# A change to a kernel

A Trainium2 kernel in Tile for eight cores. Each change is traced through the code before it is run; then its result is given, and at the end why.

## The inputs

From the reference program:

~~~python
kernel_name = 'mk_conv_preact_d2_conv_nhwc768_r2_c73782'
~~~

The reference program's inputs, by name, type and shape, before any split over the cores:

~~~text
x: bfloat16 [2, 48, 48, 384]
L0_conv_registers: bfloat16 [16, 384]
L0_conv_qkv_w: bfloat16 [1152, 384]
L0_conv_qkv_b: bfloat16 [1152]
L0_conv_out_w: bfloat16 [384, 384]
L0_conv_out_b: bfloat16 [384]
L1_conv_qkv_w: bfloat16 [1152, 384]
L1_conv_qkv_b: bfloat16 [1152]
L1_conv_proj_w: bfloat16 [384, 384]
L1_conv_proj_b: bfloat16 [384]
L1_conv_rel_pos_h: bfloat16 [63, 32]
L1_conv_rel_pos_w: bfloat16 [63, 32]
~~~

## The kernel

This version passes the check below. Parts that the changes do not touch are left out, as marked.

~~~python
import contextlib
import numpy as np
import ml_dtypes
from concourse import bass, mybir
BF = mybir.dt.bfloat16
F32 = mybir.dt.float32
I32 = mybir.dt.int32
ALU = mybir.AluOpType
AF = mybir.ActivationFunctionType
AX = mybir.AxisListType
C = 384
NH = 12
TOK = 576
NTOK = 2304
BR, BC = 4, 16
NBLK = 9
NK = 236
KT = 118
SCALE = float(1.0 / np.sqrt(32.0))
# ... lines 20 to 41 left out
        for bi, (qr, qc, kr, kc) in enumerate(_blocks()):
# ... lines 43 to 64 left out
HEADROOM = 70.0
TINY = 1e-35
LOST = 1e-30
PAIRS = [(0, 1), (2, 3), (4, 5), (6, 7), (8, 9), (10, 11)]
ALLC = [list(range(8))]
def kernel(tc, ins, outs):
    nc = tc.nc
    consts = {
        "onehot": nc.inline_tensor(_onehot_np(), name="c_onehot"),
        "mask": nc.inline_tensor(_mask_np(), name="c_mask"),
        "group": nc.inline_tensor(_group_np(), name="c_group"),
        "ident": nc.inline_tensor(_blockones_np(), name="c_ident"),
    }
    pid = nc.partition_id()
    with tc.sbuf_pool(name="flags", bufs=1) as fp:
# ... lines 80 to 82 left out
        with tc.If(flag > 0):
            _forward(tc, ins, outs, consts, pid, None, True)
def _forward(tc, ins, outs, consts, pid, bad, slow):
    nc = tc.nc
    blocks = _blocks()
# ... lines 88 to 93 stand in the diff
        r0 = l0.enter_context(tc.sbuf_pool(name="r0", bufs=3))
        ps0 = l0.enter_context(tc.tile_pool(name="ps0", bufs=2, space=bass.MemoryType.PSUM))
# ... lines 96 to 98 left out
        def ps_m():
            return pools["p"].tile([128, 512], F32, name="M", tag="M", bufs=4 if pools["p"] is ps0 else 1)
        idb = per.tile([128, 256], BF, name="idb")
        nc.sync.dma_start(out=idb[:], in_=consts["ident"][:, :])
# ... lines 103 to 108 stand in the diff
            return kaug[h][:].rearrange("p (t c) -> p t c", t=6)
        xin = stage(7)[0:96]
        w0raw, w1raw = [stage(11), stage(10)], [stage(9), stage(8)]
        xh0 = p0.tile([72, 2, C], BF, name="xh0")
        xh1 = p0.tile([72, 2, C], BF, name="xh1")
# ... lines 114 to 116 left out
        nc.sync.dma_start(
            out=xh0[:],
            in_=xf[bass.ds(((pid + 7) & 7) * TOK + 432, 144), :].rearrange("(t p) c -> p t c", p=72),
        )
        nc.sync.dma_start(
            out=xh1[:],
            in_=xf[bass.ds(((pid + 1) & 7) * TOK, 144), :].rearrange("(t p) c -> p t c", p=72),
# ... lines 124 to 133 stand in the diff
        nc.sync.dma_start(out=regs[:], in_=ins["L0_conv_registers"][:, :])
        braw = p0.tile([24, 128], BF, name="braw")
# ... lines 136 to 140 left out
        mask = p0.tile([KT, NBLK, 128], BF, name="mask")
        nc.sync.dma_start(
            out=mask[:], in_=consts["mask"][bass.ds((pid & 3) * KT, KT), :].rearrange("p (a b) -> p a b", a=NBLK)
        )
        rph = p0.tile([63, 2, 4, 32], BF, name="rph")
# ... lines 146 to 151 stand in the diff
        sxb = [
            sxa[:, 0:512].bitcast(BF),
# ... lines 154 to 156 left out
        for kt in range(3):
            cs = slice(kt * 128, kt * 128 + 128)
            for t in range(6):
                nc.tensor.transpose(sxb[kt][:, 144 + 96 * t : 240 + 96 * t], xin[:, t, cs], ident[:96, :96])
        for kt in range(3):
            cs = slice(kt * 128, kt * 128 + 128)
# ... lines 163 to 180 stand in the diff
            y = pool.tile(shape, F32, name="y" + tag)
            t = pool.tile(shape, F32, name="t" + tag)
            nc.vector.tensor_scalar(
                y[:].bitcast(I32), v[:].bitcast(I32), -0.5, 1597463007.0, ALU.mult, ALU.add
            )
            for _ in range(3):
                nc.vector.tensor_tensor(t[:], y[:], y[:], ALU.mult)
                nc.vector.tensor_tensor(t[:], t[:], v[:], ALU.mult)
# ... lines 189 to 194 stand in the diff
                tot[:], allst[:, bass.ds(pid & 4, 4), 0:6].rearrange("p r f -> p f r"), AX.X, ALU.add
            )
            g = ps_m()
            for kt in range(3):
                nc.tensor.matmul(
                    g[0:32, 0:2], gall[:, 32 * kt : 32 * kt + 32], tot[:, 2 * kt : 2 * kt + 2],
                    start=kt == 0, stop=kt == 2,
# ... lines 202 to 207 stand in the diff
                    start=True, stop=True,
# ... lines 209 to 226 stand in the diff
            )
            cc.wait_inc(cc.sems[0], inc, acquire=[st0[:]])
        for kt in range(3):
            nc.scalar.copy(xraw[:, kt, :], sxb[kt][:, 0:864])
        def load_wt(raw, dst, engs, kts=range(3)):
            for kt in kts:
                s = ps_s2()
                sb = s[:].bitcast(BF)
# ... lines 235 to 239 left out
        w0 = p0.tile([128, 3, 1536], BF, name="w0")
        load_wt(w0raw, w0, [nc.scalar.copy, nc.vector.tensor_copy, nc.scalar.copy])
        bias = per.tile([128, 24], F32, name="bias")
        bcol = per.tile([128, 24], BF, name="bcol")
        m = ps_m()
        mb = m[:].bitcast(BF)
# ... lines 246 to 282 stand in the diff
        def gather(dst, src, bi, eng):
            _, _, kr, kc = blocks[bi]
            for kt in range(3):
                s = src[:, kt, 0:864].rearrange("p (r c) -> p r c", c=48)[:, kr : kr + 10, kc : kc + 22]
                eng.tensor_copy(dst[:, kt, 0:220].rearrange("p (r c) -> p r c", c=22), s)
            eng.tensor_copy(dst[:, :, 220:236], src[:, :, 864:880])
        for hg in range(3):
# ... lines 290 to 313 left out
            nc.scalar.activation(
# ... lines 315 to 317 left out
                bias=bias[:, hg : hg + 1],
            )
# ... lines 320 to 327 stand in the diff
            prod[:],
            amx[:, 0, :].unsqueeze(2).to_broadcast([128, 3, 4]),
            gall[:, 480:484].unsqueeze(1).to_broadcast([128, 3, 4]),
            ALU.mult,
        )
# ... lines 333 to 349 stand in the diff
            return q[:, qr : qr + 4, qc : qc + 16]
        def l0_scores(bi, kblk):
            ps = []
            for jj in range(2):
                s = ps_s2()
                s3 = s[:].rearrange("p (a b) -> p a b", a=2)
                for hg in range(3):
                    for t in range(2):
                        for j2 in range(2):
                            j = 2 * jj + j2
                            nc.tensor.matmul(
                                s3[:KT, j2, (hg * 2 + t) * 64 : (hg * 2 + t + 1) * 64],
                                kblk[32 * j : 32 * j + 32, hg, t * KT : t * KT + KT],
                                q_of(j, hg, bi),
# ... lines 364 to 370 stand in the diff
                nc.vector.tensor_tensor(pv, pv, mk, ALU.mult)
                ps.append(p)
            return ps
        def l0_scores_slow(bi, kblk):
            m = ps_m()
            mb = m[:].bitcast(BF)
            for t in range(2):
                nc.tensor.transpose(mb[0:64, t * 128 : t * 128 + KT], mask[:, bi, t * 64 : t * 64 + 64], ident[:KT, :KT])
            neg = r0.tile([64, NK], F32, name="negs", bufs=1)
            nc.vector.tensor_scalar(
                neg[:].rearrange("p (t k) -> p t k", t=2),
# ... lines 382 to 388 stand in the diff
                    P = slice(32 * j, 32 * j + 32)
                    nc.vector.tensor_copy(qc[P, :].rearrange("p (r c) -> p r c", c=16), q_of(j, hg, bi))
                    m = ps_m()
                    nc.tensor.matmul(m[0:64, 0:NK], qc[P, :], kblk[32 * j : 32 * j + 32, hg, :], start=True, stop=True)
                    sm = r0.tile([64, NK], F32, name="sms", bufs=2)
# ... lines 394 to 405 left out
        def l0_v(vs, t, xblk):
            m = ps_m()
            for kt in range(3):
                nc.tensor.matmul(
                    m[:KT, 0:C],
                    xblk[:, kt, t * KT : t * KT + KT],
                    w0[:, kt, 768:1152],
# ... lines 413 to 433 stand in the diff
                rc[:n, :], ov[:, :, 32], TINY, 3e38, ALU.max, ALU.min, accum_out=min0[:n, ip : ip + 1]
            )
            nc.vector.reciprocal(rc[:n, :], rc[:n, :])
            on = r0.tile([128, C], BF, name="on0")
            nc.vector.tensor_tensor(
                on[:n, :].rearrange("p (h e) -> p h e", e=32),
                ov[:, :, 0:32],
                rc[:n, :].unsqueeze(2).to_broadcast([n, NH, 32]),
                ALU.mult,
            )
            return on
        def l0_out(bis, on):
            n = 64 * len(bis)
            m = ps_m()
            mb = m[:].bitcast(BF)
            for kt in range(3):
                nc.tensor.transpose(mb[:, kt * 128 : kt * 128 + n], on[:n, kt * 128 : kt * 128 + 128], ident[:n, :n])
            ot_ = r0.tile([128, 3, 128], BF, name="oT0")
            nc.vector.tensor_copy(ot_[:, :, 0:n], mb[:, 0:384].rearrange("p (a b) -> p a b", a=3)[:, :, 0:n])
            m = ps_m()
            for ot in range(3):
                for kt in range(3):
                    nc.tensor.matmul(
                        m[:, ot * 128 : ot * 128 + n],
# ... lines 458 to 488 stand in the diff
                nc.tensor.transpose(
                    mb[:, n * 64 : n * 64 + 63], rph[:, n, :, :].rearrange("p a b -> p (a b)"), ident[:63, :63]
                )
            mr = mb[:, 0:128].rearrange("p (a b) -> p a b", a=2)
            nc.vector.tensor_copy(rev[:, :, 0:63], mr[:, :, 0:63])
            for n in range(2):
                r = rev[:, n, 0:63]
                ap = bass.AP(r.tensor, r.offset + 62, [list(r.ap[0]), [-1, 63]])
                nc.vector.tensor_copy(ext[:, n, 32:95], ap)
# ... lines 498 to 513 stand in the diff
            for n in range(2):
                nc.tensor.matmul(m[:, 64 * n : 64 * n + 63], bones, rq[:, n, 0:63], start=True, stop=True)
            nc.vector.tensor_reduce(
                relb[:], m[:, 0:128].rearrange("p (a b) -> p a b", a=2)[:, :, 0:63], AX.X, ALU.max
            )
        def l1_consts_ab(j):
            P = slice(32 * j, 32 * j + 32)
# ... lines 521 to 523 left out
            def last(s, n, w):
                return bass.AP(s.tensor, s.offset + 47, [list(s.ap[0]), [1, n], [0, w]])
            eng = nc.gpsimd
            hs, ws = exh[P, :], ext[P, 1, :]
            eng.tensor_copy(ab[P, 0:12, 32 * j : 32 * j + 32], ident[P, P].unsqueeze(1).to_broadcast([32, 12, 32]))
            eng.tensor_tensor(ab[P, 0:12, a : a + 32], win(hs, 12, 0, 32), last(hs, 12, 32), ALU.subtract)
# ... lines 530 to 582 stand in the diff
        pools["p"] = st.enter_context(tc.tile_pool(name="pp", bufs=1, space=bass.MemoryType.PSUM))
        def ps_s():
            return pools["p"].tile([128, 1536], F32, name="S", tag="S", bufs=2)
        def ps_o():
            return pools["p"].tile([128, 512], F32, name="O", tag="O")
        rs, nb = group_norm(st1, p1, "1", 1e-5)
        xq = p1.tile([128, 3, TOK], BF, name="xq")
# ... lines 590 to 609 stand in the diff
            s = ps_s()
# ... lines 611 to 619 left out
            nc.scalar.activation(
                qT[:, hg, :].rearrange("p (a b) -> p a b", a=2), halves(s), AF.Identity,
                scale=SCALE, bias=bq[:, hg : hg + 1],
            )
        v1 = p1.tile([128, 18, 6, 96], BF, name="v1")
# ... lines 625 to 628 left out
        def q_norm():
            nc.vector.tensor_tensor(xq[:], qT[:], qT[:], ALU.mult)
            for hg in range(3):
                s = ps_s()
                for hh in range(2):
                    nc.tensor.matmul(
                        s[:, hh * 512 : hh * 512 + 288], bones, xq[:, hg, hh * 288 : hh * 288 + 288],
# ... lines 636 to 642 stand in the diff
            for b0 in range(0, w, 512):
                b1 = min(w, b0 + 512)
                for kt in range(3):
                    nc.tensor.matmul(
                        ps[:, b0:b1],
                        w1[:, kt, C + hg * 128 : C + hg * 128 + 128],
                        xkf[:, kt, c0 + b0 : c0 + b1],
                        start=kt == 0,
                        stop=kt == 2,
                    )
            if on_act:
                nc.scalar.activation(kst[:, hg, c0:c1], ps[:, 0:w], AF.Identity, bias=bias[:, 15 + hg : 16 + hg])
            else:
                nc.vector.tensor_scalar(kst[:, hg, c0:c1], ps[:, 0:w], bias[:, 15 + hg : 16 + hg], None, ALU.add)
        def k_norm(hg, i, c0, c1, ps):
            w = c1 - c0
            sq = r1.tile([128, 1536], BF, name="p1t", tag="p1t", bufs=4)
            nc.vector.tensor_tensor(sq[:, 0:w], kst[:, hg, c0:c1], kst[:, hg, c0:c1], ALU.mult)
            for b0 in range(0, w, 512):
                b1 = min(w, b0 + 512)
                nc.tensor.matmul(ps[:, b0:b1], bones, sq[:, b0:b1], start=True, stop=True)
            nc.vector.tensor_reduce(km[:, hg, i : i + 1], ps[:, 0:w], AX.X, ALU.max)
        def k_shift(hg, n):
            v = p1.tile([128, 3], F32, name=f"v2{hg}")
            nc.vector.tensor_reduce(v[:, 0:1], km[:, hg, 0:n], AX.X, ALU.max)
            nc.vector.tensor_scalar(v[:, 1:3], relb[:], 4.0, None, ALU.mult)
            nc.vector.tensor_scalar(v[:], v[:], 1e-30, None, ALU.max)
            y = rsqrt(v, p1, f"k{hg}", [128, 3])
            nc.vector.tensor_tensor(v[:], v[:], y[:], ALU.mult)
            nc.vector.tensor_reduce(y[:, 0:1], v[:], AX.X, ALU.add)
            nc.vector.tensor_scalar(y[:, 0:1], y[:, 0:1], -1.02, None, ALU.mult)
            nc.vector.tensor_scalar(crow[:, hg, :], qn[:, hg, :], y[:, 0:1], HEADROOM, ALU.mult, ALU.add)
        def k_dma(hg):
            for j in range(4):
                P = slice(32 * j, 32 * j + 32)
                nc.sync.dma_start(out=kaug[4 * hg + j][P, :], in_=kst[P, hg, :])
        def c_dma(hg):
# ... lines 680 to 697 stand in the diff
            o4 = [b.rearrange("p (k r c) -> p k r c", k=3, r=12) for b in banks]
            Ps = [slice(32 * j, 32 * j + 32) for j in range(4)]
            q4 = [
                qT[P, :, :].rearrange("p k (r c) -> p k r c", c=48)[:, :, :, 12 * cq : 12 * cq + 12] for P in Ps
# ... lines 702 to 707 left out
            for cl in range(12):
                qw = 12 * cq + cl
                for j in range(4):
                    nc.tensor.matmul(
                        o4[j][:, :, :, cl], ab[Ps[j], 12 + 47 - qw, :], q4[j][:, :, :, cl],
                        start=False, stop=cl == 11,
# ... lines 714 to 722 stand in the diff
        k_dma(0)
        q_norm()
        for i, (c0, c1) in enumerate(CH):
            k_norm(0, i, c0, c1, ps_s())
        k_shift(0, 2)
# ... lines 728 to 753 stand in the diff
            tiles = []
            for ip, (h0, h1) in enumerate(PAIRS):
                units = [(tt, h) for tt in range(18) for h in (h0, h1)]
                for u0 in range(0, len(units), per_tile):
                    tiles.append((ip, units[u0 : u0 + per_tile]))
            os_, ps = {}, {}
            def spot(i):
                return (i // per_bank) * 512 + (i % per_bank) * n
# ... lines 762 to 769 stand in the diff
                            s[:, spot(i) : spot(i) + n],
                            kaug[h][:, tt * 128 : tt * 128 + 128],
                            qaug[:, h, q0 : q0 + n],
# ... lines 773 to 777 left out
                    p = r1.tile([128, 1536], BF, name="p1t", tag="p1t", bufs=4)
                    nc.scalar.activation(
                        p[:].rearrange("p (a b) -> p a b", a=3)[:, 0:nb_, 0:w],
                        s[:].rearrange("p (a b) -> p a b", a=3)[:, 0:nb_, 0:w],
# ... lines 782 to 787 stand in the diff
                    if ip not in os_:
# ... lines 789 to 796 stand in the diff
                            vw(tt, h),
                            p[:, spot(i) : spot(i) + n],
                            start=tt == 0,
                            stop=tt == 17,
# ... lines 801 to 812 stand in the diff
                        slow_head(q0, t0, min(128, n - t0), h, hb, o)
                done(ip, o)
        def slow_head(q0, t0, w, h, hb, o):
            mx = r1.tile([128, 2], F32, name="mxl")
# ... lines 817 to 829 left out
            for i, (c0, c1) in enumerate(CH):
                e = r1.tile([128, 1536], BF, name="p1t", tag="p1t", bufs=4)
                nc.scalar.activation(e[:w, 0 : c1 - c0], ss[i][:w, 0 : c1 - c0], AF.Exp, bias=nm[:w, :])
                for u in range(0, (c1 - c0) // 128, 2):
# ... lines 834 to 841 left out
                    for v in range(2):
                        tt = c0 // 128 + u + v
                        nc.tensor.matmul(
                            o[hb : hb + 64, t0 : t0 + w], vw(tt, h), pt[:, v, 0:w], start=tt == 0, stop=tt == 17
# ... lines 846 to 868 stand in the diff
                m = ps_m()
                for kt in range(3):
                    nc.tensor.matmul(
                        m[:w, 0:C], oT[:, kt, t * 128 : t * 128 + w], w1[:, kt, 1152:1536], start=kt == 0, stop=False
# ... lines 873 to 890 left out
            with tc.collective(
                replica_groups=ALLC, shared_outs=[d for d, _ in parts] + [flall[:]] * last, sems=1
            ) as cc:
                inc = 0
                for d, src in parts:
                    inc += cc.remote_dma_broadcast_einops(
                        d, src, remote_sem=cc.sems[0],
                        repeat="R p k f -> S p R k f" if len(src.shape) == 3 else "R p f -> S p R f",
                    )
                if last:
                    inc += cc.remote_dma_broadcast_einops(
                        flall[:], flg[:], remote_sem=cc.sems[0], repeat="R p f -> S p (R f)"
                    )
                cc.wait_inc(cc.sems[0], inc, acquire=[d for d, _ in parts] + [flall[:]] * last)
# ... lines 905 to 917 left out
~~~

## The check

Each version is built for the chip and then run in the instruction-level simulator with its race detector on. The run must end, and the outputs must be finite and agree with the reference within bounds. A version can fail by a data race, a semaphore race, a deadlock, NaN or inf, wrong values, a read of memory that it has not written, or a refusal by the build. The simulator fills memory that was never written with NaN and refuses most reads of bytes that still belong to an earlier tile. Tile gives a tile its slot at its first write; tiles of one tag take their slots in the order in which the code first writes them, while other ready work may be reordered; a deadlock over slots is found when the kernel is built. The race detector takes semaphore waits and drains, with what follows from them, as order. Queue order serves between TensorE's matmuls and transposes, except in the row-tile case below; on another engine it does not order a compute instruction's write after an earlier compute instruction's read, whatever the distance. It also counts as data races, when nothing orders them, two engines on one PSUM bank and 32-partition quadrant, reads included; two matmuls from different row tiles of one tiling mode into one bank and quadrant; and two Pool instructions in which different Q7 cores both read or both write the same 16 partitions, the cores being counted from each operand's start partition. A wait on an engine's compute instruction covers its earlier compute instructions. Most reads of SBUF or PSUM bytes last written under another tensor's name are refused, padding included.

## Change 1, to the kernel above

~~~diff
--- before.py
+++ after.py
@@ -88,6 +88,8 @@
     xf = ins["x"][:, :, :, :].rearrange("b h w c -> (b h w) c")
     of = outs[0][:, :, :, :].rearrange("b h w c -> (b h w) c")
     with contextlib.ExitStack() as st:
+        E = mybir.EngineType
+        st.enter_context(tc.manual_schedule(engines={E.PE, E.Activation, E.DVE, E.Pool}))
         per = st.enter_context(tc.sbuf_pool(name="per", bufs=1))
         l0 = contextlib.ExitStack()
         p0 = l0.enter_context(tc.sbuf_pool(name="p0", bufs=1))
@@ -103,6 +105,7 @@
         ident = idb[:, 0:128]
         bones = idb[:, 128:256]
         every = per.tile([128, 8, 3, TOK], BF, name="every")
+        every_r = every[:]
         scr = every[:].rearrange("p a b c -> p (a b c)")
         kaug = [per.tile([128, NTOK], BF, name=f"kaug{h}") for h in range(NH)]
         def stage(h):
@@ -124,10 +127,11 @@
         )
         def load_raw(eng, qkv, out, raw):
             src = ins[qkv][:, :].rearrange("(t p) c -> p t c", p=128)
-            eng.dma_start(out=raw[0][:, 0:6, :], in_=src[:, 0:6, :])
+            eng.dma_start(out=raw[0][:, 0:3, :], in_=src[:, 0:3, :])
+            eng.dma_start(out=raw[0][:, 3:6, :], in_=src[:, 3:6, :])
             eng.dma_start(out=raw[1][:, 0:3, :], in_=src[:, 6:9, :])
             eng.dma_start(out=raw[1][:, 3:6, :], in_=ins[out][:, :].rearrange("(t p) c -> p t c", p=128))
-        load_raw(nc.scalar, "L0_conv_qkv_w", "L0_conv_out_w", w0raw)
+        load_raw(nc.sync, "L0_conv_qkv_w", "L0_conv_out_w", w0raw)
         gall = per.tile([128, 484], F32, name="gall")
         nc.sync.dma_start(out=gall[:], in_=consts["group"][:, :])
         regs = p0.tile([16, C], BF, name="regs")
@@ -146,6 +150,14 @@
         for n, k in enumerate(("L1_conv_rel_pos_h", "L1_conv_rel_pos_w")):
             for j in range(4):
                 nc.sync.dma_start(out=rph[:, n, j, :], in_=ins[k][:, :])
+        ab = per.tile([128, 60, 128], BF, name="ab")
+        ones = per.tile([1, 128], BF, name="ones")
+        onesf = p0.tile([128, 128], F32, name="onesf")
+        v0 = p0.tile([KT, 8, NH, 33], BF, name="v0")
+        nc.gpsimd.memset(ones[:], 1.0)
+        nc.gpsimd.memset(onesf[:], -1.01 * SCALE)
+        nc.gpsimd.memset(v0[:, :, :, 32:33], 1.0)
+        nc.gpsimd.memset(ab[:], 0.0)
         xraw = p0.tile([128, 3, 864], BF, name="xraw")
         sxa = ps_s2()
         sxc = ps_m()
@@ -163,18 +175,14 @@
             for t in range(2):
                 nc.tensor.transpose(sxb[kt][:, 72 * t : 72 * t + 72], xh0[:, t, cs], ident[:72, :72])
                 nc.tensor.transpose(sxb[kt][:, 720 + 72 * t : 792 + 72 * t], xh1[:, t, cs], ident[:72, :72])
-        def chan_stats(chunks, pool, tag, ncol):
-            n = len(chunks(0))
-            bs = pool.tile([128, 3, n, 6], F32, name="bs" + tag)
+        def pack_stats(bs, pool, tag, ncol):
             mv = pool.tile([128, 3, 2], F32, name="mv" + tag)
             pay = pool.tile([128, ncol], F32, name="pay" + tag)
             p3 = pay[:, 0:6].rearrange("p (a b) -> p a b", b=2)
             for kt in range(3):
-                for i, ap in enumerate(chunks(kt)):
-                    nc.vector.bn_stats(bs[:, kt, i, :], ap)
                 nc.vector.bn_aggr(mv[:, kt, :], bs[:, kt, :, :].rearrange("p a b -> p (a b)"))
+            nc.vector.tensor_tensor(p3[:, :, 1], mv[:, :, 0], mv[:, :, 0], ALU.mult)
             nc.vector.tensor_copy(p3[:, :, 0], mv[:, :, 0])
-            nc.vector.tensor_tensor(p3[:, :, 1], mv[:, :, 0], mv[:, :, 0], ALU.mult)
             nc.vector.tensor_tensor(p3[:, :, 1], p3[:, :, 1], mv[:, :, 1], ALU.add)
             return pay
         def rsqrt(v, pool, tag, shape):
@@ -189,6 +197,10 @@
                 nc.vector.tensor_scalar(t[:], t[:], -0.5, 1.5, ALU.mult, ALU.add)
                 nc.vector.tensor_tensor(y[:], y[:], t[:], ALU.mult)
             return y
+        eps_t = {}
+        for e in (1e-5, 1e-30):
+            eps_t[e] = per.tile([128, 1], F32, name=f"eps{len(eps_t)}")
+            nc.vector.memset(eps_t[e][:], e)
         def group_norm(allst, pool, tag, eps):
             tot = pool.tile([128, 6], F32, name="tot" + tag)
             nc.vector.tensor_reduce(
@@ -202,6 +214,13 @@
                 )
             g32 = pool.tile([32, 2], F32, name="g32" + tag)
             nc.vector.tensor_scalar(g32[:], g[0:32, 0:2], 0.25, None, ALU.mult)
+            m, e2 = g32[:, 0:1], g32[:, 1:2]
+            v = pool.tile([32, 2], F32, name="var" + tag)
+            nc.vector.scalar_tensor_tensor(v[:, 0:1], m, m, e2, ALU.mult, ALU.subtract)
+            nc.vector.tensor_scalar(v[:, 0:1], v[:, 0:1], 0.0, None, ALU.min)
+            nc.scalar.activation(v[:, 0:1], v[:, 0:1], AF.Sqrt, scale=-1.0, bias=eps_t[eps][0:32, :])
+            nc.vector.reciprocal(g32[:, 1:2], v[:, 0:1])
+            nc.vector.scalar_tensor_tensor(g32[:, 0:1], m, -1.0, g32[:, 1:2], ALU.mult, ALU.mult)
             for ot in range(3):
                 nc.tensor.matmul(
                     g[:, 8 + 2 * ot : 10 + 2 * ot], gall[0:32, 96 + 128 * ot : 224 + 128 * ot], g32[:],
@@ -209,18 +228,14 @@
                 )
             gs = pool.tile([128, 3, 2], F32, name="gs" + tag)
             nc.vector.tensor_copy(gs[:], g[:, 8:14].rearrange("p (a b) -> p a b", a=3))
-            m, e2 = gs[:, :, 0], gs[:, :, 1]
-            v = pool.tile([128, 3], F32, name="v" + tag)
-            nc.vector.tensor_tensor(v[:], m, m, ALU.mult)
-            nc.vector.tensor_tensor(v[:], e2, v[:], ALU.subtract)
-            nc.vector.tensor_scalar(v[:], v[:], 0.0, eps, ALU.max, ALU.add)
-            y = rsqrt(v, pool, tag, [128, 3])
-            nb = pool.tile([128, 3], F32, name="nb" + tag)
-            nc.vector.scalar_tensor_tensor(nb[:], m, -1.0, y[:], ALU.mult, ALU.mult)
-            return y, nb
+            return gs[:, :, 1], gs[:, :, 0]
         st0 = per.tile([128, 8, 6], F32, name="st0")
         st1 = per.tile([128, 8, 7], F32, name="st1")
-        pay0 = chan_stats(lambda kt: [sxb[kt][:, 144:432], sxb[kt][:, 432:720]], p0, "0", 6)
+        bs0 = p0.tile([128, 3, 2, 6], F32, name="bs0")
+        for kt in range(3):
+            for i in range(2):
+                nc.vector.bn_stats(bs0[:, kt, i, :], sxb[kt][:, 144 + 288 * i : 432 + 288 * i])
+        pay0 = pack_stats(bs0, p0, "0", 6)
         with tc.collective(replica_groups=ALLC, shared_outs=[st0[:]], sems=1) as cc:
             inc = cc.remote_dma_broadcast_einops(
                 st0[:], pay0[:], remote_sem=cc.sems[0], repeat="R p f -> S p R f"
@@ -246,37 +261,30 @@
         nc.tensor.transpose(mb[:, 0:24], braw[:], ident[:24, :24])
         nc.vector.tensor_copy(bias[:], mb[:, 0:24])
         nc.vector.tensor_copy(bcol[:], mb[:, 0:24])
-        m = ps_m()
-        for ot in range(3):
-            for kt in range(3):
-                nc.tensor.matmul(
-                    m[:, ot : ot + 1],
-                    w0[:, kt, 1152 + ot * 128 : 1280 + ot * 128],
-                    bcol[:, 6 + kt : 7 + kt],
-                    start=kt == 0,
-                    stop=kt == 2,
-                )
-        ob0 = p0.tile([128, 3], F32, name="ob0")
-        nc.vector.tensor_tensor(ob0[:], m[:, 0:3], bias[:, 9:12], ALU.add)
-        rs, nb = group_norm(st0, p0, "0", 1e-5)
         xn = p0.tile([128, 3, 880], BF, name="xn")
-        for kt in range(3):
-            nc.vector.tensor_scalar(
-                xn[:, kt, 0:864], xraw[:, kt, :], rs[:, kt : kt + 1], nb[:, kt : kt + 1], ALU.mult, ALU.add
-            )
         m = ps_m()
         mb = m[:].bitcast(BF)
         for kt in range(3):
             nc.tensor.transpose(mb[:, 16 * kt : 16 * kt + 16], regs[:, kt * 128 : kt * 128 + 128], ident[:16, :16])
         nc.vector.tensor_copy(xn[:, :, 864:880], mb[:, 0:48].rearrange("p (a b) -> p a b", a=3))
-        for r in w1raw:
-            nc.vector.tensor_copy(r[0:1, 0, 0:1], xn[0:1, 2, 0:1])
-        load_raw(nc.sync, "L1_conv_qkv_w", "L1_conv_proj_w", w1raw)
-        def load_onehot(h):
-            nc.vector.tensor_copy(kaug[h][0:1, 0:1], xn[0:1, 2, 0:1])
-            nc.sync.dma_start(out=kaug[h][:], in_=consts["onehot"][h % 4, :, :])
-        for h in (0, 1, 2, 3, 4, 5, 6, 7, 10, 11):
-            load_onehot(h)
+        def bias_row(w, bv, bo, name):
+            m = ps_m()
+            for kt in range(3):
+                nc.tensor.matmul(
+                    m[0:1, 0:C], bcol[:, bv + kt : bv + kt + 1], w[:, kt, 1152:1536], start=kt == 0, stop=False
+                )
+            for kt in range(3):
+                nc.tensor.matmul(
+                    m[0:1, kt * 128 : kt * 128 + 128], bcol[:, bo + kt : bo + kt + 1], ident[:], start=False, stop=kt == 2
+                )
+            row = per.tile([1, C], BF, name=name)
+            nc.vector.tensor_copy(row[:], m[0:1, 0:C])
+            return row
+        rs, nb = group_norm(st0, p0, "0", 1e-5)
+        for kt in range(3):
+            nc.vector.tensor_scalar(
+                xn[:, kt, 0:864], xraw[:, kt, :], rs[:, kt : kt + 1], nb[:, kt : kt + 1], ALU.mult, ALU.add
+            )
         kall = p0.tile([128, 3, 880], BF, name="kall")
         qall = p0.tile([128, 3, TOK], BF, name="qall")
         amx = p0.tile([128, 2, 3], F32, name="amx")
@@ -320,8 +328,6 @@
             nc.vector.tensor_reduce(
                 amx[:, 1, hg : hg + 1], qall[:, hg, :], AX.X, ALU.max, apply_absolute_value=True
             )
-        onesf = p0.tile([128, 128], F32, name="onesf")
-        nc.gpsimd.memset(onesf[:], 1.0)
         prod = p0.tile([128, 3, 4], F32, name="prod")
         nc.vector.tensor_tensor(amx[:, 0, :], amx[:, 0, :], amx[:, 1, :], ALU.mult)
         nc.vector.tensor_tensor(
@@ -333,17 +339,25 @@
         m = ps_m()
         nc.tensor.matmul(m[:, 0:12], onesf[:], prod[:].rearrange("p a b -> p (a b)"), start=True, stop=True)
         shift0 = p0.tile([128, 1], F32, name="shift0")
-        nc.vector.tensor_reduce(shift0[:], m[:, 0:12], AX.X, ALU.max)
-        nc.vector.tensor_scalar(shift0[:], shift0[:], -1.01 * SCALE, HEADROOM, ALU.mult, ALU.add)
-        nc.vector.tensor_scalar(shift0[:], shift0[:], 0.0, None, ALU.min)
+        nc.vector.tensor_reduce(shift0[:], m[:, 0:12], AX.X, ALU.min)
+        nc.vector.tensor_scalar(shift0[:], shift0[:], HEADROOM, None, ALU.add)
         min0 = per.tile([128, 5], F32, name="min0")
         nc.vector.memset(min0[:], 1.0)
-        v0 = p0.tile([KT, 8, NH, 33], BF, name="v0")
-        nc.gpsimd.memset(v0[:, :, :, 32:33], 1.0)
         x1 = per.tile([128, 3, TOK], BF, name="x1")
-        xb1 = p0.tile([128, 3, TOK], F32, name="xb1")
-        for kt in range(3):
-            nc.vector.tensor_scalar(xb1[:, kt, :], xraw[:, kt, 144:720], ob0[:, kt : kt + 1], None, ALU.add)
+        xsend = per.tile([128, 3, TOK], BF, name="xsend")
+        kblks = {}
+        def load_kblk(bi):
+            kblks[bi] = r0.tile([128, 3, NK], BF, name="kblk")
+            gather(kblks[bi], kall, bi, nc.vector)
+        load_kblk(0)
+        for r in w1raw:
+            nc.vector.tensor_copy(r[0:1, 0, 0:1], xn[0:1, 2, 0:1])
+        load_raw(nc.sync, "L1_conv_qkv_w", "L1_conv_proj_w", w1raw)
+        def load_onehot(h):
+            nc.vector.tensor_copy(kaug[h][0:1, 0:1], xn[0:1, 2, 0:1])
+            nc.sync.dma_start(out=kaug[h][:], in_=consts["onehot"][h % 4, :, :])
+        for h in (0, 1, 2, 3, 4, 5, 6, 7, 10, 11):
+            load_onehot(h)
         def q_of(j, hg, bi):
             qr, qc, _, _ = blocks[bi]
             q = qall[32 * j : 32 * j + 32, hg, :].rearrange("p (r c) -> p r c", c=48)
@@ -364,7 +378,7 @@
                                 start=True,
                                 stop=True,
                             )
-                p = r0.tile([KT, 2, 384], BF, name="p0t", tag="p0t", bufs=8)
+                p = r0.tile([KT, 2, 384], BF, name="p0t", tag="p0t", bufs=6)
                 nc.scalar.activation(p[:], s3[:KT, :, 0:384], AF.Exp, scale=SCALE, bias=shift0[:KT, :])
                 pv = p[:].rearrange("p a (h b) -> p (a h) b", b=128)
                 mk = mask[:, bi, :].unsqueeze(1).to_broadcast([KT, 6, 128])
@@ -382,7 +396,7 @@
                 mb[0:64, 0:256].rearrange("p (t k) -> p t k", t=2)[:, :, 0:KT],
                 1e30, -1e30, ALU.mult, ALU.add,
             )
-            ps = [r0.tile([KT, 2, 384], BF, name="p0t", tag="p0t", bufs=8) for _ in range(2)]
+            ps = [r0.tile([KT, 2, 384], BF, name="p0t", tag="p0t", bufs=6) for _ in range(2)]
             for hg in range(3):
                 for j in range(4):
                     qc = r0.tile([128, 64], BF, name="qcs", bufs=2)
@@ -413,21 +427,20 @@
                     start=kt == 0,
                     stop=kt == 2,
                 )
-            nc.scalar.copy(v0[:, 2 * vs + t, :, 0:32], m[:KT, 0:C].rearrange("p (h e) -> p h e", e=32))
-        def l0_pv(ip, bis, pss):
-            n = 64 * len(bis)
-            o = ps_m()
-            for b2, bi in enumerate(bis):
-                for h in range(NH):
-                    hg, j = h // 4, h % 4
-                    for t in range(2):
-                        nc.tensor.matmul(
-                            o[64 * b2 : 64 * b2 + 64, 33 * h : 33 * h + 33],
-                            pss[b2][j // 2][:, j % 2, (hg * 2 + t) * 64 : (hg * 2 + t + 1) * 64],
-                            v0[:, 2 * (bi % 4) + t, h, :],
-                            start=t == 0,
-                            stop=t == 1,
-                        )
+            eng = nc.vector.tensor_copy if t else nc.scalar.copy
+            eng(v0[:, 2 * vs + t, :, 0:32], m[:KT, 0:C].rearrange("p (h e) -> p h e", e=32))
+        def l0_pv(o, b2, bi, ps):
+            for h in range(NH):
+                hg, j = h // 4, h % 4
+                for t in range(2):
+                    nc.tensor.matmul(
+                        o[64 * b2 : 64 * b2 + 64, 33 * h : 33 * h + 33],
+                        ps[j // 2][:, j % 2, (hg * 2 + t) * 64 : (hg * 2 + t + 1) * 64],
+                        v0[:, 2 * (bi % 4) + t, h, :],
+                        start=t == 0,
+                        stop=t == 1,
+                    )
+        def l0_norm(o, ip, n):
             ov = o[:n, 0 : 33 * NH].rearrange("p (h e) -> p h e", e=33)
             rc = r0.tile([128, NH], F32, name="rc0")
             nc.vector.tensor_scalar(
@@ -458,31 +471,29 @@
                         w0[:, kt, 1152 + ot * 128 : 1280 + ot * 128],
                         ot_[:, kt, 0:n],
                         start=kt == 0,
-                        stop=kt == 2,
-                    )
+                        stop=False,
+                    )
+                nc.tensor.matmul(
+                    m[:, ot * 128 : ot * 128 + n], ob0[:, ot * 128 : ot * 128 + 128], ones[:, 0:n], start=False, stop=True
+                )
             for b2, bi in enumerate(bis):
                 qr, qc, _, _ = blocks[bi]
                 def blk(ap):
                     return ap.rearrange("p k (r c) -> p k r c", c=48)[:, :, qr : qr + 4, qc : qc + 16]
                 a = m[:, 0:384].rearrange("p (k n) -> p k n", k=3)[:, :, 64 * b2 : 64 * b2 + 64]
                 nc.vector.tensor_tensor(
-                    blk(x1[:]), a.rearrange("p k (r c) -> p k r c", c=16), blk(xb1[:]), ALU.add
+                    blk(x1[:]), a.rearrange("p k (r c) -> p k r c", c=16), blk(xraw[:, :, 144:720]), ALU.add
                 )
         w1 = per.tile([128, 3, 1536], BF, name="w1")
-        ob1 = per.tile([1, C], BF, name="ob1")
-        ones = per.tile([1, 128], BF, name="ones")
         ext = per.tile([128, 2, 96], BF, name="ext")
         rev = per.tile([128, 2, 64], BF, name="rev")
         exh = per.tile([128, 60], BF, name="exh")
-        ab = per.tile([128, 60, 128], BF, name="ab")
         relb = per.tile([128, 2], F32, name="relb")
         def l1_consts_a():
             load_wt(w1raw, w1, [nc.scalar.copy, nc.vector.tensor_copy, nc.scalar.copy])
             load_onehot(8)
             load_onehot(9)
         def l1_consts_t():
-            nc.gpsimd.memset(ones[:], 1.0)
-            nc.gpsimd.memset(ab[:], 0.0)
             m = ps_m()
             mb = m[:].bitcast(BF)
             for n in range(2):
@@ -498,16 +509,6 @@
                 nc.vector.tensor_copy(ext[:, n, 0:32], rev[:, n, 62:63].to_broadcast([128, 32]))
             nc.vector.tensor_copy(exh[:, 0:59], ext[:, 0, bass.ds(36 - (pid & 3) * 12, 59)])
         def l1_consts_b():
-            m = ps_m()
-            for kt in range(3):
-                nc.tensor.matmul(
-                    m[0:1, 0:C], bcol[:, 18 + kt : 19 + kt], w1[:, kt, 1152:1536], start=kt == 0, stop=False
-                )
-            for kt in range(3):
-                nc.tensor.matmul(
-                    m[0:1, kt * 128 : kt * 128 + 128], bcol[:, 21 + kt : 22 + kt], ident[:], start=False, stop=kt == 2
-                )
-            nc.vector.tensor_copy(ob1[:], m[0:1, 0:C])
             rq = p0.tile([128, 2, 64], BF, name="rq")
             nc.vector.tensor_tensor(rq[:, :, 0:63], rev[:, :, 0:63], rev[:, :, 0:63], ALU.mult)
             m = ps_m()
@@ -530,53 +531,67 @@
             eng.tensor_tensor(ab[P, 0:12, d + 2 : d + 17], win(hs, 12, 32, 15), last(hs, 12, 15), ALU.subtract)
             eng.tensor_tensor(ab[P, 12:60, b : b + 32], win(ws, 48, 0, 32), last(ws, 48, 32), ALU.subtract)
             eng.tensor_tensor(ab[P, 12:60, d + 17 : d + 32], win(ws, 48, 32, 15), last(ws, 48, 15), ALU.subtract)
-        pairs0 = [(0, 1), (2, 3), (4, 5), (6, 7), (8,)]
-        pss, ons = {}, {}
         xblks = [r0.tile([128, 3, NK], BF, name="xblk", tag="xblk", bufs=NBLK) for _ in range(NBLK)]
+        l1_consts_t()
         for bi in range(NBLK):
             gather(xblks[bi], xn, bi, nc.gpsimd)
-        l1_consts_t()
         for j in range(4):
             l1_consts_ab(j)
         with tc.collective(replica_groups=ALLC, shared_outs=[st1[:], every[:]], sems=4) as cc:
             incs = []
             def send_rows(i):
                 t = slice(192 * i, 192 * i + 192)
+                nc.vector.tensor_copy(xsend[:, i, :].rearrange("p (k t) -> p k t", k=3), x1[:, :, t])
                 incs.append(
                     cc.remote_dma_broadcast_einops(
-                        every[:, :, :, t], x1[:, :, t], remote_sem=cc.sems[i], repeat="R p k f -> S p R k f"
+                        every_r[:, :, i, :], xsend[:, i, :], remote_sem=cc.sems[i], repeat="R p f -> S p R f"
                     )
                 )
-            for step in range(len(pairs0) + 2):
-                if step < len(pairs0):
-                    bis = pairs0[step]
-                    pss[step] = []
-                    for bi in bis:
-                        kblk = r0.tile([128, 3, NK], BF, name="kblk")
-                        gather(kblk, kall, bi, nc.vector)
-                        pss[step].append((l0_scores_slow if slow else l0_scores)(bi, kblk))
-                        l0_v(bi % 4, 0, xblks[bi])
-                        l0_v(bi % 4, 1, xblks[bi])
-                if 1 <= step <= len(pairs0):
-                    ons[step - 1] = l0_pv(step - 1, pairs0[step - 1], pss[step - 1])
-                if step >= 2:
-                    l0_out(pairs0[step - 2], ons[step - 2])
-                if step == 1:
-                    l1_consts_a()
-                if step == 3:
+            bs1 = per.tile([128, 3, 3, 6], F32, name="bs1")
+            def stats_rows(i):
+                for kt in range(3):
+                    nc.vector.bn_stats(bs1[:, kt, i, :], x1[:, kt, 192 * i : 192 * i + 192])
+            pss, outs_ = {}, []
+            for bi in range(NBLK + 1):
+                if bi < NBLK:
+                    if bi + 1 < NBLK:
+                        load_kblk(bi + 1)
+                    pss[bi] = (l0_scores_slow if slow else l0_scores)(bi, kblks[bi])
+                    l0_v(bi % 4, 0, xblks[bi])
+                    l0_v(bi % 4, 1, xblks[bi])
+                if bi == 0:
+                    ob0 = bias_row(w0, 6, 9, "ob0")
+                if bi == 1:
                     l1_consts_b()
-                    send_rows(0)
-                if step == 4:
-                    send_rows(1)
-            pay1 = chan_stats(lambda kt: [x1[:, kt, 192 * i : 192 * i + 192] for i in range(3)], per, "1", 7)
+                if bi >= 1:
+                    b = bi - 1
+                    if b % 2 == 0:
+                        o = ps_m()
+                    l0_pv(o, b % 2, b, pss.pop(b))
+                    if outs_:
+                        l0_out(*outs_.pop())
+                        if b == 4:
+                            send_rows(0)
+                            stats_rows(0)
+                        if b == 6:
+                            send_rows(1)
+                            stats_rows(1)
+                    if b % 2 == 1 or b == NBLK - 1:
+                        bis = (b - 1, b) if b % 2 else (b,)
+                        outs_.append((bis, l0_norm(o, b // 2, 64 * len(bis))))
+            l0_out(*outs_.pop())
+            stats_rows(2)
+            pay1 = pack_stats(bs1, per, "1", 7)
             nc.vector.tensor_reduce(pay1[:, 6:7], min0[:], AX.X, ALU.min)
             inc1 = cc.remote_dma_broadcast_einops(
                 st1[:], pay1[:], remote_sem=cc.sems[3], repeat="R p f -> S p R f"
             )
             send_rows(2)
+            l1_consts_a()
+            ob1 = bias_row(w1, 18, 21, "ob1")
             cc.wait_inc(cc.sems[3], inc1, acquire=[st1[:]])
             for i in range(3):
-                cc.wait_inc(cc.sems[i], incs[i], acquire=[every[:, :, :, 192 * i : 192 * i + 192]])
+                cc.wait_inc(cc.sems[i], incs[i], acquire=[every_r[:, :, i, :]])
         l0.close()
         p1 = st.enter_context(tc.sbuf_pool(name="p1", bufs=1))
         r1 = st.enter_context(tc.sbuf_pool(name="r1", bufs=2))
@@ -590,20 +605,19 @@
         xk = p1.tile([128, 3, 4, TOK], BF, name="xk")
         bq = p1.tile([128, 3], F32, name="bq")
         nc.vector.tensor_scalar(bq[:], bias[:, 12:15], SCALE, None, ALU.mult)
+        ev = every[:].rearrange("p s b (k t) -> p s b k t", k=3)
         for kt in range(3):
             nc.scalar.activation(
                 xq[:, kt, :], x1[:, kt, :], AF.Identity, scale=rs[:, kt : kt + 1], bias=nb[:, kt : kt + 1]
             )
             nc.vector.tensor_scalar(
-                xk[:, kt, :, :], every[:, bass.ds(pid & 4, 4), kt, :], rs[:, kt : kt + 1], nb[:, kt : kt + 1],
-                ALU.mult, ALU.add,
+                xk[:, kt, :, :].rearrange("p s (b t) -> p s b t", b=3), ev[:, bass.ds(pid & 4, 4), :, kt, :],
+                rs[:, kt : kt + 1], nb[:, kt : kt + 1], ALU.mult, ALU.add,
             )
         xkf = xk[:].rearrange("p k r t -> p k (r t)")
         kst = scr[:, 0:6912].rearrange("p (k t) -> p k t", k=3)
         qT = p1.tile([128, 3, TOK], BF, name="qT")
         qn = p1.tile([128, 3, TOK], BF, name="qn")
-        tiny = p1.tile([128, 1], F32, name="tiny")
-        nc.vector.memset(tiny[:], 1e-30)
         def halves(s):
             return s[:].rearrange("p (a b) -> p a b", a=3)[:, 0:2, 0:288]
         for hg in range(3):
@@ -636,7 +650,7 @@
                         start=True, stop=True,
                     )
                 nc.scalar.activation(
-                    qn[:, hg, :].rearrange("p (a b) -> p a b", a=2), halves(s), AF.Sqrt, bias=tiny[:]
+                    qn[:, hg, :].rearrange("p (a b) -> p a b", a=2), halves(s), AF.Sqrt, bias=eps_t[1e-30][:]
                 )
         def k_chunk(hg, c0, c1, ps, on_act):
             w = c1 - c0
@@ -680,18 +694,21 @@
             for j in range(4):
                 d = 32 * ((j + 3) % 4)
                 nc.sync.dma_start(out=qaug[d : d + 1, 4 * hg + j, :], in_=crow[32 * j : 32 * j + 1, hg, :])
-        def v_tile(tt):
-            m = ps_m()
-            for kt in range(3):
-                nc.tensor.matmul(
-                    m[:, 0:C],
-                    xkf[:, kt, tt * 128 : tt * 128 + 128],
-                    w1[:, kt, 768:1152],
-                    start=kt == 0,
-                    stop=kt == 2,
-                )
-            vd = v1[:, tt, :, :].rearrange("p a (b e) -> p a b e", e=32)[:, :, 0:3:2, :]
-            nc.vector.tensor_copy(vd, m[:, 0:C].rearrange("p (a b e) -> p a b e", a=6, b=2))
+        def v_group(hg, t0, n, ps, evac):
+            for i in range(n):
+                tt = t0 + i
+                for kt in range(3):
+                    nc.tensor.matmul(
+                        ps[:, i * 128 : i * 128 + 128],
+                        xkf[:, kt, tt * 128 : tt * 128 + 128],
+                        w1[:, kt, 768 + hg * 128 : 896 + hg * 128],
+                        start=kt == 0,
+                        stop=kt == 2,
+                    )
+            pv = ps[:, 0 : n * 128].rearrange("p (t b e) -> p t b e", b=4, e=32)
+            for pr in range(2):
+                vd = v1[:, t0 : t0 + n, 2 * hg + pr, :].rearrange("p t (b e) -> p t b e", e=32)[:, :, 0:3:2, :]
+                evac(vd, pv[:, :, 2 * pr : 2 * pr + 2, :])
         def rel_quarter(cq):
             s, m = ps_s(), ps_m()
             banks = [s[:, 0:432], s[:, 512:944], s[:, 1024:1456], m[:, 0:432]]
@@ -714,9 +731,8 @@
                     )
             qa = qaug[:].rearrange("p (k j) (r c) -> p k j r c", j=4, c=48)
             for j in range(4):
-                for k in range(3):
-                    eng = nc.scalar.copy if j % 2 else nc.vector.tensor_copy
-                    eng(qa[:, k, j, :, 12 * cq : 12 * cq + 12], o4[j][:, k, :, :])
+                eng = nc.scalar.copy if j % 2 else nc.vector.tensor_copy
+                eng(qa[:, :, j, :, 12 * cq : 12 * cq + 12], o4[j])
         CH = ((0, 1536), (1536, 2304))
         for c0, c1 in CH:
             k_chunk(0, c0, c1, ps_s(), c0 == 0)
@@ -728,26 +744,37 @@
         for cq in range(4):
             rel_quarter(cq)
         c_dma(0)
-        def k_back(hg):
-            for i in range(5):
-                c0, c1 = 512 * i, min(NTOK, 512 * i + 512)
-                k_chunk(hg, c0, c1, ps_m(), False)
-            k_dma(hg)
-            for i in range(5):
-                c0, c1 = 512 * i, min(NTOK, 512 * i + 512)
-                k_norm(hg, i, c0, c1, ps_m())
-            k_shift(hg, 5)
-            c_dma(hg)
+        v_group(0, 0, 12, ps_s(), nc.vector.tensor_copy)
+        v_group(0, 12, 6, ps_s(), nc.scalar.copy)
+        def background(hg):
+            spans = [(i, 512 * i, min(NTOK, 512 * i + 512)) for i in range(5)]
+            jobs = [lambda c0=c0, c1=c1: k_chunk(hg, c0, c1, ps_m(), False) for _, c0, c1 in spans]
+            def first_norm():
+                k_dma(hg)
+                k_norm(hg, 0, 0, 512, ps_m())
+            jobs.append(first_norm)
+            jobs += [lambda i=i, c0=c0, c1=c1: k_norm(hg, i, c0, c1, ps_m()) for i, c0, c1 in spans[1:]]
+            def shift():
+                k_shift(hg, 5)
+                c_dma(hg)
+            jobs.append(shift)
+            jobs += [
+                lambda t0=t0: v_group(hg, t0, min(4, 18 - t0), ps_m(), nc.vector.tensor_copy) for t0 in range(0, 18, 4)
+            ]
+            return jobs
+        todo = background(1) + background(2)
         def vw(tt, h):
             return v1[:, tt, h // 2, 32 * (h % 2) : 32 * (h % 2) + 64]
         min1 = p1.tile([128, 24], F32, name="min1")
         nc.vector.memset(min1[:], 1.0)
+        rc = p1.tile([128, 448], F32, name="rc")
+        nc.vector.memset(rc[:], 1.0)
         flg = p1.tile([128, 1], F32, name="flg")
         flall = p1.tile([128, 8], F32, name="flall")
         col = [0]
         yA = scr[:, 0 : 8 * 4 * C].rearrange("p (r t c) -> p r t c", r=8, t=4)
         yB = xk[:].rearrange("p k r t -> p (k r t)")[:, 0 : 8 * C].rearrange("p (r t c) -> p r t c", r=8, t=1)
-        def heads_fast(q0, n, done, before):
+        def heads_fast(q0, n, done):
             LAG = 2
             per_bank = 512 // n
             per_tile = 3 * per_bank
@@ -762,8 +789,6 @@
             for it in range(len(tiles) + LAG):
                 if it < len(tiles):
                     ip, us = tiles[it]
-                    if it == 0 or tiles[it - 1][0] != ip:
-                        before(ip)
                     s = ps_s()
                     for i, (tt, h) in enumerate(us):
                         nc.tensor.matmul(
@@ -782,6 +807,9 @@
                         AF.Exp,
                     )
                     ps[it] = p
+                    since = it - [x[0] for x in tiles].index(ip)
+                    if todo and (ip == 0 or since < LAG or since >= LAG + 4):
+                        todo.pop(0)()
                 if it >= LAG:
                     ip, us = tiles[it - LAG]
                     h0, h1 = PAIRS[ip]
@@ -789,8 +817,6 @@
                         os_[ip] = ps_o()
                     o, p = os_[ip], ps.pop(it - LAG)
                     for i, (tt, h) in enumerate(us):
-                        if ip == 0 and h == h0 and q0 == 0:
-                            v_tile(tt)
                         hb = 0 if h == h0 else 64
                         nc.tensor.matmul(
                             o[hb : hb + 64, 0:n],
@@ -801,12 +827,10 @@
                         )
                     if us[-1] == (17, h1):
                         done(ip, o)
-        def heads_slow(q0, n, done, before):
-            if q0 == 0:
-                for tt in range(18):
-                    v_tile(tt)
+        def heads_slow(q0, n, done):
+            while todo:
+                todo.pop(0)()
             for ip, (h0, h1) in enumerate(PAIRS):
-                before(ip)
                 o = ps_o()
                 for h, hb in ((h0, 0), (h1, 64)):
                     for t0 in range(0, n, 128):
@@ -846,23 +870,23 @@
                         )
         def attend(q0, n, yall):
             oT = r1.tile([128, 3, 448], BF, name="oT1", bufs=1)
-            def before(ip):
-                if q0 == 0 and ip in (1, 3):
-                    k_back((ip + 1) // 2)
             def done(ip, o):
-                for h, ob, sb in ((PAIRS[ip][0], 0, 32), (PAIRS[ip][1], 96, 64)):
-                    rc = r1.tile([128, 448], F32, name="rc1", bufs=1)
+                hs = ((PAIRS[ip][0], 0, 32), (PAIRS[ip][1], 96, 64))
+                for h, ob, sb in hs:
                     nc.vector.tensor_scalar(
                         rc[ob : ob + 32, 0:n], o[sb : sb + 32, 0:n], TINY, 3e38, ALU.max, ALU.min,
                         accum_out=min1[ob : ob + 32, col[0] : col[0] + 1],
                     )
                     col[0] += 1
-                    nc.vector.reciprocal(rc[ob : ob + 32, 0:n], rc[ob : ob + 32, 0:n])
+                osb = r1.tile([128, 448], F32, name="osb", bufs=1)
+                nc.vector.tensor_copy(osb[:, 0:n], o[:, 0:n])
+                nc.vector.reciprocal(rc[:, 0:n], rc[:, 0:n])
+                for h, ob, _ in hs:
                     j = h % 4
                     nc.vector.tensor_tensor(
-                        oT[32 * j : 32 * j + 32, h // 4, 0:n], o[ob : ob + 32, 0:n], rc[ob : ob + 32, 0:n], ALU.mult
-                    )
-            (heads_slow if slow else heads_fast)(q0, n, done, before)
+                        oT[32 * j : 32 * j + 32, h // 4, 0:n], osb[ob : ob + 32, 0:n], rc[ob : ob + 32, 0:n], ALU.mult
+                    )
+            (heads_slow if slow else heads_fast)(q0, n, done)
             y = r1.tile([128, 4, C], BF, name="y1", bufs=1)
             tts = [(t, min(128, n - t * 128)) for t in range((n + 127) // 128)]
             for t, w in tts:
~~~

### Trace

1. Diff, in order.
- `manual_schedule` fixes PE, Activation, DVE and Pool to code order. `every_r` is added.
- `load_raw` splits one load in two, issued from sync.
- `ab`, `ones`, `onesf` and `v0` are allocated and memset early on Pool.
- `chan_stats` becomes `pack_stats`; `eps_t` is added.
- `group_norm` finishes rstd and shift on 32 rows.
- `bs0` is filled inline. `ob0` becomes a row from `bias_row`.
- `shift0` takes its sign and scale from `onesf` and loses its min with 0.
- `xb1` is removed, `xsend` added, `p0t` goes from 8 to 6 slots.
- `l0_pv` runs per block, with `l0_norm` separate. `l0_out` adds the bias by a K=1 matmul.
- The L0 loop runs per block. `every` is sent in layout [s, b, (k t)].
- `v_tile` becomes `v_group`; the `todo` list replaces `before`; `rel_quarter` evacuates whole banks.
- `done` uses a persistent `rc` and a copy `osb`.

2. Group norm. `g32` holds mean and E[x²]. `v = m*m - e2` is minus the variance, is clipped to at most 0, and Sqrt with `scale=-1.0` and the eps bias gives sqrt(var+eps). The reciprocal goes to column 1, and column 0 becomes -m·rstd. The second matmul broadcasts both, so `gs[:, :, 1]` is rs and `gs[:, :, 0]` is nb, matching `return gs[:, :, 1], gs[:, :, 0]`. Does column 1 get overwritten while still needed? E2 was consumed by the first `scalar_tensor_tensor`. Both eps tiles are memset before any call; their names are eps0 and eps1.

3. `shift0`. The matmul gives -1.01·SCALE·sum; the min over 12 columns is the most negative bound, and 70 is added. Can dropping the clamp overflow? The exponent is at most 70, so p is at most about 2.5e30; 236 keys sum to about 6e32, below 3e38. The reciprocal is about 1.7e-33, still a normal fp32. The common factor cancels in the normalisation.

4. Bias rows. `bias_row(w0, 6, 9, "ob0")` puts K=128, M=1 matmuls on m[0:1, 0:384], then adds the identity-selected bias with `start=False` on set bits. It runs at bi=0; the first `l0_out` is at b=2 (bi=3). In `l0_out`, the last matmul has K=1: lhsT [1,128], rhs `ones[:, 0:n]`. Its written bits are set by the three before it. Could this be the row-tile hazard? The K=128 matmuls take the whole array and the K=1 ones all start at row 0, so no two different row tiles of one mode meet. `ones` is memset on Pool before the loop. The residual is `xraw[:, :, 144:720]`, 576 = 12·48, matching `blk(x1[:])`.

5. L0 loop by hand. bi=0: `load_kblk(1)`, scores 0, v 0, ob0. bi=1: scores 1, v 1, `l1_consts_b`, then b=0 opens `o` and does pv. bi=2: scores 2, v 2, pv for b=1, norm, append (0,1). bi=3: b=2 opens a new `o`, then `l0_out((0,1))`. bi=5: b=4 runs `l0_out((2,3))`, so blocks 0 to 3 are done and `send_rows(0)` (blocks 0 to 2) is covered. b=6 finishes blocks 4 and 5, so row 1 is covered. At b=8 (6,7) goes out and (8,) is appended; the final `l0_out` precedes `stats_rows(2)` and `send_rows(2)`.

6. Can code order lock the slots? Tag M has 4. `o` stays live from b even to b odd; between come two tiles in `l0_out` and two in `l0_v`, five in all counting `o`. They are not simultaneous: the four short tiles are each consumed and freed in turn, and a tile takes any free slot at its first write. `o` needs one of four, the others share three. The slow variant's tiles are as short-lived. `p0t`: two blocks times two tiles are live, 4 of 6. `kblk`: two live of 3. `v0` slots are bi%4, with lag 1.

7. Are the L1 constants ordered after their moves? `l1_consts_t` now precedes `l1_consts_ab` and writes `ext`, `rev` and `exh`; `l1_consts_b` at bi=1 needs only `rev`. The memset of `ab` is Pool over 128 partitions, and later Pool writes to ab[P] for j = 1, 2 and 3 come from other Q7 cores. The Trainium skill says consecutive Pool instructions are no barrier between cores. These are overlapping writes of one tile, and Tile supplies the semaphore for that dependence; manual order does not remove it. `w1` is now loaded after the loop, before `ob1` and before `l0.close()`; `w1raw` (kaug 8, 9) is not overwritten until `load_onehot(8)` and `(9)`.

8. `every` layout. `xsend[:, i, :]` is (k t), 3·192 = 576, and goes to `every_r[:, :, i, :]`. The reader takes `ev[:, ds, :, kt, :]`, shape [128,4,3,192], against xk viewed "p s (b t)", token 192b+t. Shapes and order agree. Each of the three `acquire`s names one i, and together they cover the tile. Each send has its own third of `xsend`, so no send source is overwritten.

9. V. `v_group` output pr writes `v1[..., 2*hg+pr, 0:3:2, :]` from heads 2pr and 2pr+1, as `vw` expects. 12·128 = 1536 columns are 3 banks, and no 128-column output straddles one. Each start clears only finished neighbours' bits, not their data.

10. `todo` deadline. `oT` has 448 columns, so take n=448 first (the call lines are left out): 3 units per tile, 12 tiles per pair. Each hg gives 5+1+4+1+5 = 16 jobs. ip=0 pops 12; ip=1 pops at since 0, 1, 6..11, making 20. Pair 2 is the first to read hg 1, whose 16 jobs are done. ip=2 brings 28, and ip=3 the last four, before pair 4. `p1t`: tiles it, it-1, it-2 and one `sq` are 4 of 4, and the `sq` frees after its matmul and reads. The slow path drains `todo` first.

11. `done`. rc rows 32 to 95 are memset to 1 and stay 1 under the whole-tile reciprocal. `osb` and `rc` are both read at `ob`, the same start quadrant, so the two-SBUF-input hazard is absent. `o` has all 128 rows written by the two heads. `rel_quarter` copies give each engine its own banks, with three free dims on each side.

12. Space. In L0, `xb1` (6912 B) and two `p0t` (3072 B) go; `xsend` (3456 B) and small rows come. In L1 the growth is about 6 KB from `xsend`, `ob0` and `osb`, `rc` replacing `rc1`. The full total cannot be formed, since tiles such as `qaug` are left out.

13. Weighing. No fault follows from the printed lines. The riskiest access is the half-filled `o` held across blocks under fixed order, closed by `outs_` and the short-lived M tiles leaving three slots free; next is the re-laid `every`, closed by the matching `ev` view. Residual risk lies in L1 space and manual order inside `If`. The forecast is a pass.

Verdict before the run: it passes the check (chance of passing: 77 in 100).

### Result

The version passed the check.

## Why change 1 passed

A near version deadlocked:

~~~text
concourse.bass_interp.DeadlockException: Deadlock detected!
Tile v0_296 (needed by I-297, InstTensorScalarPtr from kernel.py::219) is waiting for a slot of tag 'v0' (without tag= or offset=, a tile's tag is its name) of pool 'p0' (bufs=1); all of that tag's slots are held by v0_166.
If the tiles on a line above must be live at the same time, raise bufs= for their tag or give some of them another tag.
Core 0, ins I-298, InstTensorScalarPtr from kernel.py::220 deadlocked waiting for instruction I-297, InstTensorScalarPtr from kernel.py::219 to complete in instruction I-298
[cut]
~~~

From that version to this one:

~~~diff
--- before.py
+++ after.py
@@ -216,5 +216,5 @@
             nc.vector.tensor_scalar(g32[:], g[0:32, 0:2], 0.25, None, ALU.mult)
             m, e2 = g32[:, 0:1], g32[:, 1:2]
-            v = pool.tile([32, 2], F32, name="v" + tag)
+            v = pool.tile([32, 2], F32, name="var" + tag)
             nc.vector.scalar_tensor_tensor(v[:, 0:1], m, m, e2, ALU.mult, ALU.subtract)
             nc.vector.tensor_scalar(v[:, 0:1], v[:, 0:1], 0.0, None, ALU.min)
~~~

The break would come from a shared tag. A tile without `tag=` or `offset=` takes its name as tag, and pool `p0` has `bufs=1`. The change allocates `v0 = p0.tile([KT, 8, NH, 33], ...)` early and writes it with `nc.gpsimd.memset(v0[:, :, :, 32:33], 1.0)` before `group_norm(st0, p0, "0", 1e-5)`. That tile stays live until the last `l0_pv`, and the values it needs come through `xn`, hence through `group_norm`.

In the near version the scratch tile is `name="v" + tag`, which is "v0" for tag "0". The message says so: `v0_296` waits for a slot of tag 'v0', held by `v0_166`. `v0_166` cannot be released before `group_norm` ends, and `group_norm` cannot go on without `v0_296`, so the build finds a cycle. `name="var" + tag` gives "var0", a tag of its own.

The kernel before the change also had `name="v" + tag` in `p0`. There the scratch tile was written first and finished, and the large `v0` was allocated and memset only afterwards, so one slot served both in turn. The tag rule is stated by the message.

The trace in hindsight. The trace foresaw the pass without reaching its decisive line: step 1 notes that `v0` is allocated and memset early on Pool, and step 2 gives the names eps0 and eps1, but neither sets the new scratch name, `"var" + tag`, against `v0` in a one-slot pool. Step 6 tests slots of tag M, `p0t` and `kblk` and leaves out one-slot tags. The result settles step 12's open space total and step 13's doubt about code order, for the build and, on the paths that ran, for the simulator. Step 10 takes n=448 first without seeing the call lines, as it says. No run on a chip is shown.

To carry over. When a change moves a tile's first write earlier in a pool with `bufs=1`, spell out every computed name such as `"v" + tag` in that pool and check that none equals the moved tile's name while it is live.
